# A change to a kernel

A Trainium2 kernel in raw Bass. Each change is traced through the code before it is run; then its result is given, and at the end why.

## The kernel

This version passes the check below. Parts that the changes do not touch are left out, as marked.

~~~python
from contextlib import ExitStack
import concourse.bass as bass
from concourse import mybir
F32 = mybir.dt.float32
BF16 = mybir.dt.bfloat16
ALU = mybir.AluOpType
ACT = mybir.ActivationFunctionType
AX_X = mybir.AxisListType.X
B, C, HW = 64, 3, 96
PS = 16
NP = HW // PS
POS = NP * NP + 1
D = 192
DH2 = D // 2
SH = 5
FEAT = PS * PS * SH * C
HEADS, DH = 12, 16
HH = HEADS // 2
F = 768
FC = F // 128
TOPK = max(1, int(round(0.15 * POS)))
EPS = 1e-5
IB = 16
ITERS = B // IB
UNITS = 2
GI = 3
GROUPS = 3
SLOTS = GI * GROUPS
GT = GI * POS
UT = SLOTS * POS
UR = [min(UT, IB * POS - u * UT) for u in range(UNITS)]
SEL = GI * TOPK
USEL = SEL * GROUPS
HS = HH * SEL
XP = NP * IB
ROWS = PS + 2
MAIN = C * PS * PS
EDGE = 2 * C * PS
WIN = MAIN + 2 * EDGE
KW = MAIN // 128
CH = KW + 2
WCOL = D + 2
CHUNK = [128] * KW + [EDGE, EDGE + 1]
PER = 24
GS = PER // (UNITS * GROUPS)
US = PER // UNITS
TJOBS = 16
TS_ = PER // (TJOBS // 2)
UP = US // FC
def plan(before, after):
    order = []
# ... lines 52 to 62 left out
    turn = [pieces("turn", n) for n in range(TJOBS)]
    patch = [pieces("patch", n) for n in range(UNITS * GROUPS)]
# ... lines 65 to 73 left out
    stages("logits", [patch[0], patch[1]])
    stages("shares flip3", [[], [], patch[2], []])
    stages("context out", [patch[3], [], patch[4], []])
# ... lines 77 to 85 stand in the diff
    x_d, cls_d = A["x"], A["cls_tok"]
    with ExitStack() as ctx:
        def sb(name, shape, dt=F32):
            return ctx.enter_context(nc.sbuf_tensor(name, shape, dt))
        def sem(name):
            return ctx.enter_context(nc.semaphore(name))
        ps = ctx.enter_context(nc.psum_tensor("ps", [128, 8, 512], F32))
        ident = sb("ident", [128, 128])
        ones = sb("ones", [128, 128])
        same = sb("same", [GT, GI, POS])
        before = sb("before", [GT, GI, POS])
        same_sel = sb("same_sel", [GT, GI, TOPK])
        slot_no = sb("slot_no", [GT, GI, TOPK])
        head_mask = sb("head_mask", [DH2, HH, SEL])
        img_of_tok = sb("img_of_tok", [GI, GI, POS], BF16)
        img_of_sel = sb("img_of_sel", [GI, HH, GI, TOPK], BF16)
        other_img = sb("other_img", [GI, GI, POS], BF16)
# ... lines 103 to 119 stand in the diff
        tok_bias = sb("tok_bias", [GT, D])
        w_attn = sb("w_attn", [DH2, 2, 3 * D])
        w_qT = sb("w_qT", [DH2, 2, D])
        w_kT = sb("w_kT", [DH2, 2, D])
        w_qk = sb("w_qk", [DH2, 2, D])
        gcol = sb("gcol", [DH2, 4, 2])
        wz = sb("wz", [DH2 + 1, 2, ZC + 2 * D])
        wz_b = sb("wz_b", [1, ZC + 2 * D])
        wo = sb("wo", [DH2 + 1, 2, D])
# ... lines 129 to 134 stand in the diff
        wins = sb("wins", [XP, NP, WIN + 1])
        wcnt = sb("wcnt", [XP, WIN])
        winT = sb("winT", [128, CH, UNITS, UT])
# ... lines 138 to 150 left out
        eT = per_unit("eT", [DH2 + 1, 2, UT])
        z2T = per_unit("z2T", [DH2 + 1, 2, UT])
        shareT = per_unit("shareT", [GT, 2, UT])
        uT = [shareT[u][0:DH2] for u in range(UNITS)]
        pick = per_unit("pick", [GT, GROUPS, USEL])
        pickT = per_unit("pickT", [USEL, UT])
        zselT = per_unit("zselT", [DH2 + 1, 2, USEL])
# ... lines 158 to 160 left out
        at = probs
        lsc = per_unit("lsc", [HS, 4, 2 * GROUPS])
        prT = [shareT[u][:, :, 0:GROUPS * HS] for u in range(UNITS)]
        ctm = [pr[u][0:DH2].rearrange("p x k -> p (x k)")[:, 0:2 * GROUPS * HS] for u in range(UNITS)]
        ctxT = per_unit("ctxT", [DH2 + 1, 2, USEL])
# ... lines 166 to 173 stand in the diff
            "k_mm k_ev sg_exp sg_add score rank_mm rk1 rk2 rk3 pick_done not_sel sy_done pool_mm al1 al2 al3 mix1 mix2 mix3 "
            "pT_ev zs_mm zs_ev q_mm qb_done l_mm l_max l_nb l_exp l_rcp pr_done prT_mm prT_a prT_d c_mm ctm_done "
            "ctx_done ao_mm ao_ev x_mm hh_done bn3 bn3_agg v3_ready r3_ready z2_done z2T_mm z2T_a z2T_d base1 base2 up_mm gelu_done dn_mm fin_done"
# ... lines 177 to 181 left out
            def wait(self, name, n):
                self.eng.wait_ge(s[name], self.b + n)
# ... lines 184 to 187 left out
            def before(self, name, n=0):
                if self.i is not FIRST:
                    self.wait(name, -n)
        FIRST = 0
        def turns(eng, do):
            def run(i, order):
                for name, k in order:
                    if name in ("up", "down"):
                        tile = i - 1
                    elif name in ("halo", "copy", "squares", "turn", "patch"):
                        tile = i + 1
                    else:
# ... lines 200 to 206 stand in the diff
            run(ITERS - 1, plan(True, False))
            run(ITERS, AFTER_LAST)
        def bank(u, k):
# ... lines 210 to 221 left out
        def pool_bank(u, g, n=D + 1, o=0):
            return bank(u, 0)[0:GT, g * 256 + o:g * 256 + n] if g < 2 else bank(u, 1)[0:GT, o:n]
        def x_bank(u, g):
# ... lines 225 to 252 stand in the diff
                    r0, r1 = max(0, PS * y - 1), min(HW, PS * y + PS + 1)
                    o = r0 - (PS * y - 1)
# ... lines 255 to 260 stand in the diff
                t.wait("main_copied", PER)
                t.wait("edge_copied", PER)
                load_images(i + 1)
# ... lines 264 to 272 left out
        def _(pool):
            g = nc.gpsimd
            done = [0]
            def step(ins):
                done[0] += 1
                ins.then_inc(s["c_pool"], 1)
# ... lines 279 to 345 stand in the diff
                    src = st5[:, :, a * (ROWS - 1), :, :].rearrange("p c w x -> p w c x")
                    g.tensor_copy(w5[:, :, 0, a, :, :], src).then_inc(s["edge_copied"], PER // 4)
                for a in range(2):
# ... lines 349 to 362 stand in the diff
            def sums(t, u):
                rsqrt(t, u, mom[u][:, 3, :], mom[u][:, 4, :], "m_veps", "rp_ready")
            def token(t, u):
                rsqrt(t, u, sc[u][:, 0, :], sc[u][:, 1, :], "v1_ready", "r1_ready")
            def attend(t, u):
# ... lines 368 to 375 left out
            def shares(t, u):
                t.unit("l_rcp", u)
                g.tensor_tensor(pr[u][:], pr[u][:], lsc[u][:, 3, :].rearrange("p (x a) -> p x a", a=1)
                                .broadcast_to((HS, 2 * GROUPS, GT)), ALU.mult).then_inc(s["pr_done"], US)
            def scatter(t, u):
                rsqrt(t, u, sc[u][:, 6, :], sc[u][:, 7, :], "v3_ready", "r3_ready")
                if t.i is not FIRST:
                    pool.wait_ge(s["out_done"], t.i * STORED)
                g.tensor_tensor(base[u][:], h[u][:], hid[u][:], ALU.add).then_inc(s["base1"], US)
# ... lines 385 to 445 stand in the diff
                t.group("tok_mm", u, g)
                if n == 0:
                    t.before("h_done")
                copy(raw[u][:, g, :], spare(n)[0:GT, 0:WCOL], "raw_ev", GS)
            def flip1(t, u):
                t.wait("eT_mm", US * u + US // 2)
# ... lines 452 to 499 left out
            def flip4(t, u):
                t.wait("z2T_mm", US * u + US // 2)
                copy(z2T[u][0:DH2, 0, :], bank(u, 2)[0:DH2, 0:UT], "z2T_a", US)
            def up(t, k):
                u, m = divmod(k, FC)
                t.wait("up_mm", US * u + UP * (m + 1))
# ... lines 506 to 512 stand in the diff
            v = nc.vector
            done = [0]
            def step(ins):
# ... lines 516 to 581 stand in the diff
                t.unit("raw_ev", u)
                v.tensor_scalar(m[:, 0, :], raw[u][:, :, D], 1.0 / FEAT, None, ALU.mult).then_inc(s["m_mu"], US)
                t.unit("m_mu", u)
                v.tensor_tensor(m[:, 1, :], m[:, 0, :], m[:, 0, :], ALU.mult).then_inc(s["m_sq"], US)
                t.unit("m_sq", u)
                v.scalar_tensor_tensor(out=m[:, 2, :], in0=raw[u][:, :, D + 1], scalar=1.0 / FEAT, in1=m[:, 1, :],
                                       op0=ALU.mult, op1=ALU.subtract).then_inc(s["m_var"], US)
# ... lines 589 to 735 left out
            def flip4(t, u):
                t.unit("z2T_mm", u)
                v.tensor_copy(z2T[u][0:DH2, 1, :], bank(u, 1)[0:DH2, 0:UT]).then_inc(s["z2T_d"], US)
            def down(t, k):
                u, g = divmod(k, GROUPS)
                n = real(u, g)
# ... lines 742 to 787 stand in the diff
                        if c == 0:
                            tile.group(done, u, g)
                        last = t.transpose(bank(u, banks[c])[0:DH2, g * GT:(g + 1) * GT],
                                           src[u][:, g, c * DH2:(c + 1) * DH2], ident[0:GT, 0:GT])
                    last.then_inc(s[name], US // 2)
            def turn(tile, n):
                j, half = n // 2, n % 2
                if n == 0:
                    tile.wait("main_copied", PER)
                    tile.wait("edge_copied", PER)
                if j == CH - 1:
                    tile.wait("cnt_used", PER)
                if j > 0:
                    tile.wait("ev_d" if half else "ev_a", TS_ * j)
                elif tile.i is not FIRST:
                    if type(tile.i) is int and tile.i == 1:
                        tile.wait("raw_ev", half * GS - GS)
                    else:
                        pe.wait_ge(s["fin_done"], tile.b - 2 * PER + PER + half * GS - GS)
                for w in range(3):
                    last = t.transpose(spare(half)[0:CHUNK[j], w * XP:(w + 1) * XP],
                                       wins[:, 3 * half + w, sum(CHUNK[:j]):sum(CHUNK[:j + 1])], ident[0:XP, 0:XP])
                last.then_inc(s["tr_d" if half else "tr_a"], TS_)
            def patch(tile, n):
                u, g = divmod(n, GROUPS)
# ... lines 813 to 818 stand in the diff
                    last = t.matmul(spare(n)[0:GT, 0:WCOL], winT[0:CHUNK[j], j, u, g * GT:(g + 1) * GT],
                                    w_eff[0:CHUNK[j], j, :], start=(j == 0), stop=(j == CH - 1))
                last.then_inc(s["tok_mm"], GS)
            def flip1(tile, u):
                to_columns(tile, u, e, "e_done", "eT_mm", (0, 1))
            def uv(tile, u):
# ... lines 825 to 870 left out
                tile.unit("score", u)
# ... lines 872 to 953 left out
            def down(tile, k):
                u, g = divmod(k, GROUPS)
                n = real(u, g)
                if k == 0:
                    tile.wait("gelu_done", PER)
                if k >= 2:
                    tile.wait("fin_done", GS * (k - 1))
                for m in range(FC):
# ... lines 962 to 973 stand in the diff
def kernel(**inputs):
    import numpy as _np
# ... lines 976 to 990 left out
~~~

## The check

Each version is built for the chip and then run in the instruction-level simulator with its race detector on. The run must end, and the outputs must be finite and agree with the reference within bounds. A version can fail by a data race, a semaphore race, a deadlock, NaN or inf, wrong values, a read of memory that it has not written, or a refusal by the build. The simulator fills memory that was never written with NaN and refuses most reads of bytes that still belong to an earlier tile. The race detector takes semaphore waits and drains, with what follows from them, as order. Queue order serves between TensorE's matmuls and transposes, except in the row-tile case below; on another engine it does not order a compute instruction's write after an earlier compute instruction's read, whatever the distance. It also counts as data races, when nothing orders them, two engines on one PSUM bank and 32-partition quadrant, reads included; two matmuls from different row tiles of one tiling mode into one bank and quadrant; and two Pool instructions in which different Q7 cores both read or both write the same 16 partitions, the cores being counted from each operand's start partition. A wait on an engine's compute instruction covers its earlier compute instructions. Most reads of SBUF or PSUM bytes last written under another tensor's name are refused, padding included.

## Change 1, to the kernel above

~~~diff
--- before.py
+++ after.py
@@ -77,9 +77,20 @@
     stages("scatter", [patch[5], []])
     stages("norm3 flip4")
     return order
-BEFORE_FIRST = ([("halo", 0)] + [("copy", n) for n in range(NP)] + [("squares", n) for n in range(NP)]
-                + [("turn", n) for n in range(TJOBS)] + [("patch", n) for n in range(UNITS * GROUPS)])
+def prologue():
+    order = [("halo", 0)] + [("copy", n) for n in range(NP)] + [("attn", 0), ("qk", 0)]
+    for n in range(NP):
+        order += ([("shift", n)] if n < SH else []) + [("squares", n)]
+    for j in range(CH):
+        order += [("turn", 2 * j), ("turn", 2 * j + 1), ("window", j)]
+    order += [("colsum", 0)] + [("patch", n) for n in range(2)] + [("rows", 0)]
+    order += [("patch", n) for n in range(2, 4)] + [("bias", 0)] + [("patch", n) for n in range(4, UNITS * GROUPS)]
+    return order + [("ready", 0)]
 AFTER_LAST = [("up", n) for n in range(UNITS * FC)] + [("down", n) for n in range(UNITS * GROUPS)]
+DIAG = 128 + PS
+BAND = DIAG + PS * PS
+EROW = (C - 1 + C) * PS
+ECOL = (2 * C - 1) * PS + PS // 2
 ZC = 2 * D + 2
 NEG = -1e30
 def vit_tower(nc, A, out):
@@ -103,17 +114,15 @@
         cls_rows = sb("cls_rows", [1, 2, GT])
         minus_half = sb("minus_half", [128, 4])
         counts = sb("counts", [XP, WIN], BF16)
-        px_ok = sb("px_ok", [128, 4])
+        px_ok = sb("px_ok", [128, 2])
         px_sel = sb("px_sel", [128, 2, 8])
         late = sb("late", [128, 5868])
-        w_raw = late[:, 0:SH * 2 * C * D].rearrange("p (s a c d) -> p s a c d", s=SH, a=2, c=C)
+        w_raw = late[:, 0:2 * SH * C * D].rearrange("p (a f d) -> p a f d", a=2, d=D)
         o_p = FC * sum(UR)
         gelu_t = [late[:, FC * sum(UR[:u]):FC * sum(UR[:u + 1])].rearrange("p (m t) -> p m t", m=FC) for u in range(UNITS)]
         proj = [late[0:GT, o_p + u * GROUPS * ZC:o_p + (u + 1) * GROUPS * ZC].rearrange("p (g n) -> p g n", g=GROUPS)
                 for u in range(UNITS)]
-        gb_raw = sb("gb_raw", [128, SH, 2, 2, SH * C])
-        w_edge = sb("w_edge", [EDGE, 2, D])
-        gb_edge = sb("gb_edge", [EDGE, 2, 2])
+        gb_raw = sb("gb_raw", [128, 2, 2, SH * C])
         w_eff = sb("w_eff", [128, CH, WCOL])
         rows1 = sb("rows1", [1, 2, D])
         colsum = sb("colsum", [GT, D])
@@ -129,6 +138,11 @@
         w1 = sb("w1", [DH2 + 1, 2, F])
         w1_b = sb("w1_b", [1, F])
         w2 = sb("w2", [128, FC, D])
+        w2_flat = w2[:].rearrange("p m d -> p (m d)")
+        band = w2_flat[:, 0:BAND]
+        band_left, band_right = [w2_flat[:, BAND + k * 256:BAND + (k + 1) * 256] for k in range(2)]
+        row_sel = sb("row_sel", [128, 2, EROW + EDGE])
+        col_sel = sb("col_sel", [128, 2, ECOL + EDGE])
         bm_all = sb("bm_all", [GT, D])
         bf2_all = sb("bf2_all", [GT, D])
         strips = sb("strips", [XP, C, ROWS, HW])
@@ -166,8 +180,10 @@
         ao = per_unit("ao", [USEL, D])
         base = per_unit("base", [GT, GROUPS, D])
         s = {n: sem(n) for n in (
-            "d_tok d_gb d_edge d_small d_big x_in out_done "
-            "c_pool c_dve c_act c_pe strips_zero raw_zero consts_done w_eff_ready weights_ready "
+            "d_tok0 d_tok1 d_tok2 d_tok3 d_tok4 d_gb d_attn d_small d_big x_in out_done "
+            "c_pool c_dve strips_zero shifts_ready pads_zero consts_done counts_done bands_done biases_zero "
+            "attn_mm attn_ev qk_mm qk_ev beta_mm gamma_done window_mm count_mm window_a window_d count_ev "
+            "colsum_mm colsum_ev token_bias rows_mm bias_mm weights_ready "
             "main_copied edge_copied cnt_ready cnt_used sq_ready tr_a tr_d ev_a ev_d tok_mm m_mu m_sq m_var m_veps "
             "rp_ready m_nmr t1_done h_done bn1 bn1_agg v1_ready r1_ready raw_ev e_done eT_mm eT_a eT_d u_mm u_ev v_mm v_ev s_mm s_max "
             "s_nb at_exp at_sum o_mm h2_done bn2 bn2_agg v2_ready v2b_ready r2_ready z_done hid_done zT_mm zT_a zT_d p_mm p_ev "
@@ -200,7 +216,7 @@
                         tile = i
                     if name in do:
                         do[name](Tile(eng, tile), k)
-            run(-1, BEFORE_FIRST)
+            run(-1, prologue())
             run(0, plan(False, True))
             with eng.Fori(1, ITERS - 1) as i:
                 run(i, plan(True, True))
@@ -225,28 +241,32 @@
             return bank(u, 0)[0:GT, g * 256:g * 256 + D] if g < 2 else bank(u, 1)[0:GT, 0:D]
         def real(u, g):
             return min(GT, UR[u] - GT * g)
-        tok_rows = A["L0_tok_W"].rearrange("(q f) d -> q f d", f=SH * C)
-        gb_rows = [A[n].rearrange("(q f) -> q f", f=SH * C) for n in ("L0_tok_ln_gamma", "L0_tok_ln_beta")]
+        tok_rows = A["L0_tok_W"].rearrange("(a p f) d -> p a f d", a=2, f=SH * C)
         OFF = [0, 1, -1, PS, -PS]
         edges = [
             (0, 0, 3, 0, 1), (0, 1, 4, PS * (PS - 1), 1), (1, 0, 1, 0, PS), (1, 1, 2, PS - 1, PS)]
-        N_TOK, N_EDGE = 2 * SH, len(edges) * C
         attn_w = A["L0_attn_W"].rearrange("u (c p) n -> p (u c) n", c=2)
         out_rows = out.rearrange("b n d -> (b n) d")
         def chunked(name):
             return A[name].rearrange("(c p) n -> p c n", c=2)
         def row(name):
             return A[name].rearrange("(a n) -> a n", a=1)
+        small = [
+            (rows1[:, 0, :], cls_d.rearrange("a b d -> (a b) d")), (rows1[:, 1, :], row("L0_tok_b")),
+            (wz[0:DH2, :, 0:D], chunked("L0_ffn_Wv")), (wz[0:DH2, :, D:2 * D], chunked("L0_ffn_Wm")),
+            (wz[0:DH2, :, 2 * D + 1:ZC], A["L0_ffn_Wr"].rearrange("(c p n) -> p c n", c=2, n=1)),
+            (wz[0:DH2, :, ZC:ZC + D], chunked("L0_ffn_Wk")), (wz[0:DH2, :, ZC + D:], chunked("L0_ffn_Wq")),
+            (w1[0:DH2], chunked("L0_ffn_W1")), (w1_b[:], row("L0_ffn_bf1")),
+            (wz_b[:, 0:D], row("L0_ffn_bv")), (wz_b[:, 2 * D + 1:ZC], A["L0_ffn_br"].rearrange("(a n) -> a n", a=1)),
+            (wz_b[:, ZC:ZC + D], row("L0_ffn_bk")), (wz_b[:, ZC + D:], row("L0_ffn_bq")),
+            (wo[0:DH2], chunked("L0_ffn_Wo")), (wo[DH2:, 0, :], row("L0_ffn_bo")),
+            (bm_all[:], row("L0_ffn_bm").broadcast_to((GT, D))), (bf2_all[:], row("L0_ffn_bf2").broadcast_to((GT, D))),
+        ] + [(gcol[:, k, :], A[n].rearrange("(c p) -> p c", c=2)) for k, n in
+             enumerate(("L0_ffn_g1", "L0_ffn_b1", "L0_ffn_g2", "L0_ffn_b2"))]
         ctx.enter_context(nc.allow_non_contiguous_dma(reason="columns of per-feature factors, a few hundred words"))
         block = ctx.enter_context(nc.Block())
         @block.sync
         def _(sp):
-            sp.wait_ge(s["raw_zero"], 1)
-            for k in range(SH):
-                for a in range(2):
-                    lo, hi = max(0, 128 * a + OFF[k]), min(PS * PS, 128 * (a + 1) + OFF[k])
-                    p0 = lo - 128 * a - OFF[k]
-                    sp.dma_start(w_raw[p0:p0 + hi - lo, k, a], tok_rows[lo:hi, C * k:C * (k + 1), :]).then_inc(s["d_tok"], 16)
             sp.wait_ge(s["strips_zero"], 1)
             def load_images(i):
                 for y in range(NP):
@@ -255,6 +275,16 @@
                     sp.dma_start(strips[IB * y:IB * (y + 1), :, o:o + r1 - r0, :],
                                  x_d[bass.ds(i * IB, IB), :, r0:r1, :]).then_inc(s["x_in"], 16)
             load_images(0)
+            for j, n in enumerate(("L0_tok_ln_gamma", "L0_tok_ln_beta")):
+                sp.dma_start(gb_raw[:, j], A[n].rearrange("(a p f) -> p a f", a=2, f=SH * C)).then_inc(s["d_gb"], 16)
+            sp.dma_start(w_attn[:], attn_w).then_inc(s["d_attn"], 16)
+            for k in range(SH):
+                sp.dma_start(w_raw[:, :, C * k:C * (k + 1)], tok_rows[:, :, C * k:C * (k + 1)]).then_inc(s[f"d_tok{k}"], 16)
+            sp.wait_ge(s["biases_zero"], 1)
+            for dst, src in small:
+                sp.dma_start(dst, src).then_inc(s["d_small"], 16)
+            sp.wait_ge(s["window_mm"], CH)
+            sp.wait_ge(s["count_mm"], 1)
             sp.dma_start(w2[:], A["L0_ffn_W2"].rearrange("(c p) n -> p c n", p=128)).then_inc(s["d_big"], 16)
             with sp.Fori(0, ITERS - 1) as i:
                 t = Tile(sp, i)
@@ -279,67 +309,34 @@
                 pool.wait_ge(s["c_pool"], done[0])
             step(g.memset(strips[:, :, 0, :], 0.0))
             g.memset(strips[:, :, ROWS - 1, :], 0.0).then_inc(s["strips_zero"], 1)
-            step(g.memset(w_raw[:, 1:SH, :], 0.0))
-            g.memset(gb_raw[:], 0.0).then_inc(s["raw_zero"], 1)
-            step(g.memset(ones[:], 1.0))
-            step(g.memset(minus_half[:], -0.5))
             def select(view, src, pattern, base, cm, op, fill=0.0):
                 step(g.affine_select(out=view, in_=src, compare_op=op, fill=fill, base=base,
                                      pattern=pattern, channel_multiplier=cm))
-            def band(view, step_, width, n, inner, src=None):
-                if src is None:
-                    step(g.memset(view, 1.0))
+            def blocks(view, step_, width, n, inner):
+                step(g.memset(view, 1.0))
                 select(view, view, [[-step_, n], *[[0, k] for k in inner]], 0, 1, ALU.is_ge)
                 select(view, view, [[step_, n], *[[0, k] for k in inner]], width - 1, -1, ALU.is_ge)
             step(g.memset(px_sel[:], 1.0))
             select(px_sel[:, 0, :], px_sel[:, 0, :], [[-PS, 8]], -(PS - 1), 1, ALU.not_equal)
             select(px_sel[:, 1, :], px_sel[:, 1, :], [[-PS, 8]], 0, 1, ALU.not_equal)
-            step(g.memset(px_ok[:, 2:4], 1.0))
-            select(px_ok[:, 2:3], px_ok[:, 2:3], [[0, 1]], 128 - PS - 1, -1, ALU.is_ge)
-            select(px_ok[:, 3:4], px_ok[:, 3:4], [[0, 1]], -PS, 1, ALU.is_ge)
+            step(g.memset(band, 0.0))
+            select(band, band, [[-1, BAND]], DIAG, 1, ALU.not_equal, 1.0)
             step(g.memset(ident[:], 0.0))
             select(ident[:], ident[:], [[-1, 128]], 0, 1, ALU.not_equal, 1.0)
-            step(g.memset(counts[:], float(SH)))
-            cm = counts[:, 0:MAIN].rearrange("p (c y x) -> p c y x", c=C, y=PS)
-            step(g.memset(counts[:, MAIN:], 1.0))
-            for q in (0, PS - 1):
-                step(g.memset(cm[:, :, q, :], float(SH - 1)))
-                step(g.memset(cm[:, :, :, q], float(SH - 1)))
-            for q in (0, PS - 1):
-                for r in (0, PS - 1):
-                    step(g.memset(cm[:, :, q, r], float(SH - 2)))
-            step(g.memset(wins[:, 0, MAIN + EDGE:MAIN + EDGE + EDGE // 2], 0.0))
-            step(g.memset(wins[:, NP - 1, MAIN + EDGE + EDGE // 2:WIN], 0.0))
-            step(g.memset(winT[:], 0.0))
-            band(same[:], POS, POS, GI, [POS])
-            step(g.tensor_copy(before[:], same[:]))
-            select(before[:], before[:], [[-POS, GI], [-1, POS]], 0, 1, ALU.is_gt)
-            band(same_sel[:], POS, POS, GI, [TOPK])
-            for j in range(TOPK):
-                step(g.memset(slot_no[:, :, j:j + 1], float(j)))
-            band(head_mask[:], DH, DH, HH, [SEL])
-            step(g.memset(img_of_tok[:], 0.0))
-            select(img_of_tok[:], img_of_tok[:], [[-1, GI], [0, POS]], 0, 1, ALU.not_equal, 1.0)
-            step(g.memset(other_img[:], NEG))
-            select(other_img[:], other_img[:], [[-1, GI], [0, POS]], 0, 1, ALU.not_equal, 0.0)
-            step(g.memset(img_of_sel[:], 0.0))
-            select(img_of_sel[:], img_of_sel[:], [[0, HH], [-1, GI], [0, TOPK]], 0, 1, ALU.not_equal, 1.0)
-            cr = cls_rows[:].rearrange("a k (i q) -> a k i q", i=GI)
-            step(g.memset(cls_rows[:, 0, :], 0.0))
-            step(g.memset(cr[:, 0, :, 0:1], 1.0))
-            step(g.memset(cls_rows[:, 1, :], 1.0))
-            step(g.memset(cr[:, 1, :, 0:1], 0.0))
-            for u in range(UNITS):
-                step(g.memset(pick[u][:], 0.0))
-                step(g.memset(eT[u][DH2:, 0, :], 1.0))
-                step(g.memset(z2T[u][DH2:, 0, :], 1.0))
-                step(g.memset(zselT[u][DH2:, 0, :], 1.0))
-                step(g.memset(ctxT[u][DH2:, 0, :], 1.0))
-            g.memset(w_eff[96:, CH - 1, :], 0.0).then_inc(s["consts_done"], 1)
+            step(g.memset(row_sel[:], 0.0))
+            step(g.memset(col_sel[:], 0.0))
+            for side in range(2):
+                view = row_sel[:, side, EROW:EROW + PS]
+                select(view, view, [[-1, PS]], -side * (128 - PS), 1, ALU.not_equal, 1.0)
+                view = col_sel[:, side, ECOL:ECOL + PS // 2]
+                select(view, view, [[-PS, PS // 2]], -side * (PS - 1), 1, ALU.not_equal, 1.0)
+            g.memset(minus_half[:], -0.5).then_inc(s["shifts_ready"], 1)
             w5 = wins[:, :, MAIN:WIN].rearrange("p w (k a c x) -> p w k a c x", k=2, a=2, c=C)
             st5 = strips[:].rearrange("p c y (w x) -> p c y w x", x=PS)
             def halo(t, _):
                 pool.wait_ge(s["x_in"], (t.i + 1) * (16 * NP))
+                if t.i is FIRST:
+                    pool.wait_ge(s["pads_zero"], 4)
                 t.before("tr_a")
                 t.before("tr_d")
                 for a in range(2):
@@ -349,14 +346,6 @@
                     x0 = PS - 1 if a == 0 else PS
                     src = strips[:, :, 1:PS + 1, x0:x0 + PS * (NP - 2) + 1:PS].rearrange("p c y w -> p w c y")
                     g.tensor_copy(w5[:, 1 - a:NP - a, 1, a, :, :], src).then_inc(s["edge_copied"], PER // 4)
-            def squares(t, w):
-                t.wait("edge_copied", PER)
-                t.wait("main_copied", GS * (w + 1))
-                if w > 0:
-                    t.wait("cnt_used", GS * w)
-                else:
-                    t.before("cnt_used")
-                g.tensor_tensor(wcnt[:], wins[:, w, 0:WIN], counts[:], ALU.mult).then_inc(s["cnt_ready"], GS)
             def rsqrt(t, u, src, dst, name, ready):
                 t.unit(name, u)
                 g.tensor_tensor(dst, src, minus_half[0:GT, 0:GROUPS], ALU.pow).then_inc(s[ready], US)
@@ -385,61 +374,66 @@
                 t.unit("base1", u)
                 g.tensor_tensor(base[u][:], base[u][:], bf2_all[:].rearrange("p (a d) -> p a d", a=1)
                                 .broadcast_to((GT, GROUPS, D)), ALU.add).then_inc(s["base2"], US)
-            turns(pool, dict(halo=halo, squares=squares, sums=sums, token=token, attend=attend, pool=pool_,
+            def constants(t, _):
+                for a in range(1, 1 + UNITS):
+                    u = a - 1
+                    step(g.memset(pick[u][:], 0.0))
+                    step(g.memset(eT[u][DH2:, 0, :], 1.0))
+                    step(g.memset(z2T[u][DH2:, 0, :], 1.0))
+                    step(g.memset(zselT[u][DH2:, 0, :], 1.0))
+                    step(g.memset(ctxT[u][DH2:, 0, :], 1.0))
+                blocks(same[:], POS, POS, GI, [POS])
+                step(g.tensor_copy(before[:], same[:]))
+                select(before[:], before[:], [[-POS, GI], [-1, POS]], 0, 1, ALU.is_gt)
+                blocks(same_sel[:], POS, POS, GI, [TOPK])
+                for j in range(TOPK):
+                    step(g.memset(slot_no[:, :, j:j + 1], float(j)))
+                blocks(head_mask[:], DH, DH, HH, [SEL])
+                step(g.memset(img_of_tok[:], 0.0))
+                select(img_of_tok[:], img_of_tok[:], [[-1, GI], [0, POS]], 0, 1, ALU.not_equal, 1.0)
+                step(g.memset(other_img[:], NEG))
+                select(other_img[:], other_img[:], [[-1, GI], [0, POS]], 0, 1, ALU.not_equal, 0.0)
+                step(g.memset(img_of_sel[:], 0.0))
+                select(img_of_sel[:], img_of_sel[:], [[0, HH], [-1, GI], [0, TOPK]], 0, 1, ALU.not_equal, 1.0)
+                cr = cls_rows[:].rearrange("a k (i q) -> a k i q", i=GI)
+                step(g.memset(cls_rows[:, 0, :], 0.0))
+                step(g.memset(cr[:, 0, :, 0:1], 1.0))
+                step(g.memset(cls_rows[:, 1, :], 1.0))
+                g.memset(cr[:, 1, :, 0:1], 0.0).then_inc(s["consts_done"], 1)
+            turns(pool, dict(attn=constants, halo=halo, sums=sums, token=token, attend=attend, pool=pool_,
                              shares=shares, scatter=scatter))
-        N_SMALL = 20
         @block.scalar
         def _(act):
             a_ = nc.scalar
-            act.wait_ge(s["raw_zero"], 1)
-            for k in range(SH):
-                for a in range(2):
-                    lo, hi = max(0, 128 * a + OFF[k]), min(PS * PS, 128 * (a + 1) + OFF[k])
-                    p0 = lo - 128 * a - OFF[k]
-                    for j in range(2):
-                        act.dma_start(gb_raw[p0:p0 + hi - lo, k, j, a, :], gb_rows[j][lo:hi, :]).then_inc(s["d_gb"], 16)
-            for q, side, k, first, stp in edges:
-                for c in range(C):
-                    p0 = side * (EDGE // 2) + c * PS
-                    src = tok_rows[first:first + stp * (PS - 1) + 1:stp, C * k + c, :]
-                    act.dma_start(w_edge[p0:p0 + PS, q, :], src).then_inc(s["d_edge"], 16)
-                    for j in range(2):
-                        act.dma_start(gb_edge[p0:p0 + PS, q, j:j + 1],
-                                      gb_rows[j][first:first + stp * (PS - 1) + 1:stp, C * k + c:C * k + c + 1]
-                                      ).then_inc(s["d_edge"], 16)
-            small = [
-                (rows1[:, 0, :], cls_d.rearrange("a b d -> (a b) d")), (rows1[:, 1, :], row("L0_tok_b")),
-                (w_attn[:], attn_w),
-                (wz[0:DH2, :, 0:D], chunked("L0_ffn_Wv")), (wz[0:DH2, :, D:2 * D], chunked("L0_ffn_Wm")),
-                (wz[0:DH2, :, 2 * D + 1:ZC], A["L0_ffn_Wr"].rearrange("(c p n) -> p c n", c=2, n=1)),
-                (wz[0:DH2, :, ZC:ZC + D], chunked("L0_ffn_Wk")), (wz[0:DH2, :, ZC + D:], chunked("L0_ffn_Wq")),
-                (wo[0:DH2], chunked("L0_ffn_Wo")), (wo[DH2:, 0, :], row("L0_ffn_bo")),
-                (w1[0:DH2], chunked("L0_ffn_W1")), (w1_b[:], row("L0_ffn_bf1")),
-                (bm_all[:], row("L0_ffn_bm").broadcast_to((GT, D))), (bf2_all[:], row("L0_ffn_bf2").broadcast_to((GT, D))),
-            ] + [(gcol[:, k, :], A[n].rearrange("(c p) -> p c", c=2)) for k, n in
-                 enumerate(("L0_ffn_g1", "L0_ffn_b1", "L0_ffn_g2", "L0_ffn_b2"))]
-            act.wait_ge(s["c_dve"], 1)
-            small += [(wz_b[:, 0:D], row("L0_ffn_bv")), (wz_b[:, 2 * D + 1:ZC], A["L0_ffn_br"].rearrange("(a n) -> a n", a=1)
-                       if len(A["L0_ffn_br"].shape) else A["L0_ffn_br"]),
-                      (wz_b[:, ZC:ZC + D], row("L0_ffn_bk")), (wz_b[:, ZC + D:], row("L0_ffn_bq"))]
-            assert len(small) == N_SMALL + 2
-            for dst, src in small:
-                act.dma_start(dst, src).then_inc(s["d_small"], 16)
             def copy(dst, src, name, n, scale=1.0):
                 a_.activation(dst, src, ACT.Copy, scale=scale).then_inc(s[name], n)
-            def window(t, w):
+            def copy_window(t, w):
                 if w == 0:
                     act.wait_ge(s["x_in"], (t.i + 1) * (16 * NP))
                     t.before("tr_a")
                     t.before("tr_d")
                 copy(wins[:, w, 0:MAIN].rearrange("p (c y x) -> p c y x", c=C, y=PS),
                      strips[:, :, 1:PS + 1, PS * w:PS * (w + 1)], "main_copied", GS)
+            def squares(t, w):
+                if w == 0:
+                    t.wait("edge_copied", PER)
+                t.wait("main_copied", GS * (w + 1))
+                if w > 0:
+                    t.wait("cnt_used", GS * w)
+                else:
+                    t.before("cnt_used")
+                a_.activation(wcnt[:], wins[:, w, 0:WIN], ACT.Square).then_inc(s["cnt_ready"], GS)
+            def window(t, j):
+                if j in (3, 7):
+                    t_ = j // 2
+                    act.wait_ge(s["window_mm"], j + 1)
+                    n = 128 if j < KW else EDGE
+                    copy(w_eff[0:n, j - 1:j + 1, 0:D], ps[0:n, t_, 0:2 * D].rearrange("p (c n) -> p c n", c=2), "window_a", 1)
             def turn(t, n):
                 j, half = n // 2, n % 2
                 t.wait("tr_d" if half else "tr_a", TS_ * (j + 1))
                 if n == 0:
                     t.before("tok_mm")
-                    act.wait_ge(s["consts_done"], 1)
                 copy(win_dst(j, half), win_src(j, half), "ev_d" if half else "ev_a", TS_)
             def patch(t, n):
                 u, g = divmod(n, GROUPS)
@@ -506,7 +500,9 @@
                 if k == 0:
                     t.before("dn_mm")
                 a_.activation(gelu_t[u][:, m, :], spare(m)[:, 0:UR[u]], ACT.Gelu).then_inc(s["gelu_done"], UP)
-            turns(act, dict(copy=window, turn=turn, patch=patch, flip1=flip1, uv=uv, score=score, weigh=weigh, flip2=flip2,
+            def ready(t, _):
+                act.wait_ge(s["weights_ready"], 1)
+            turns(act, dict(copy=copy_window, squares=squares, window=window, ready=ready, turn=turn, patch=patch, flip1=flip1, uv=uv, score=score, weigh=weigh, flip2=flip2,
                             project=project, router=router, pick=pick_, logits=logits, flip3=flip3, out=out_, flip4=flip4, up=up))
         @block.vector
         def _(dve):
@@ -516,66 +512,78 @@
                 done[0] += 1
                 ins.then_inc(s["c_dve"], 1)
                 dve.wait_ge(s["c_dve"], done[0])
+            v.memset(wins[:, 0, MAIN + EDGE:MAIN + EDGE + EDGE // 2], 0.0).then_inc(s["pads_zero"], 1)
+            v.memset(wins[:, NP - 1, MAIN + EDGE + EDGE // 2:WIN], 0.0).then_inc(s["pads_zero"], 1)
+            wt = winT[:].rearrange("p j u t -> p j (u t)")
+            v.memset(wt[:, :, 0:IB * POS:POS], 0.0).then_inc(s["pads_zero"], 1)
+            v.memset(wt[:, :, IB * POS:], 0.0).then_inc(s["pads_zero"], 1)
             step(v.memset(wz_b[:], 0.0))
             step(v.memset(wz_b[:, 2 * D:2 * D + 1], 1.0))
-            step(v.memset(wz[0:DH2, :, 2 * D:2 * D + 1], 0.0))
-            dve.wait_ge(s["consts_done"], 1)
-            step(v.tensor_reduce(px_ok[:, 0:1], px_sel[:, 0, :], AX_X, ALU.min))
-            step(v.tensor_reduce(px_ok[:, 1:2], px_sel[:, 1, :], AX_X, ALU.min))
-            dve.wait_ge(s["d_gb"], 16 * 4 * SH)
-            for k in (1, 2):
-                view = gb_raw[:, k].rearrange("p j a f -> p (j a f)")
-                step(v.tensor_scalar(view, view, px_ok[:, k - 1:k], None, ALU.mult))
-            for a in range(2):
-                cnt = w_eff[:, a, D:D + 1]
-                step(v.tensor_scalar(cnt, px_ok[:, 0:1], px_ok[:, 1:2], 2.0, ALU.add, ALU.add))
-                step(v.tensor_scalar(cnt, cnt, px_ok[:, 3 - a:4 - a], None, ALU.add))
-                for c in range(1, C):
-                    step(v.tensor_copy(w_eff[:, 2 * c + a, D:D + 1], cnt))
+            v.memset(wz[0:DH2, :, 2 * D:2 * D + 1], 0.0).then_inc(s["biases_zero"], 1)
+            cm = counts[:, 0:MAIN].rearrange("p (c y x) -> p c y x", c=C, y=PS)
+            inner, sides = slice(1, PS - 1), slice(0, PS, PS - 1)
+            for ys, xs, n in ((inner, inner, SH), (inner, sides, SH - 1), (sides, inner, SH - 1), (sides, sides, SH - 2)):
+                v.memset(cm[:, :, ys, xs], float(n)).then_inc(s["counts_done"], 1)
+            v.memset(counts[:, MAIN:], 1.0).then_inc(s["counts_done"], 1)
+            step(v.memset(ones[:], 1.0))
             step(v.memset(w_eff[:, 0:KW, D + 1:], 0.0))
+            step(v.memset(w_eff[96:, CH - 1, :], 0.0))
             step(v.memset(w_eff[0:EDGE, KW:, D:D + 1], 1.0))
             step(v.memset(w_eff[0:EDGE, KW:, D + 1:], 0.0))
             step(v.memset(w_eff[EDGE:EDGE + 1, CH - 1, D + 1:], 1.0))
-            dve.wait_ge(s["d_tok"], 16 * N_TOK)
-            dve.wait_ge(s["d_edge"], 16 * 3 * N_EDGE)
-            for k in range(SH):
-                for c in range(C):
-                    for a in range(2):
-                        dst, gam = w_eff[:, 2 * c + a, 0:D], gb_raw[:, k, 0, a, C * k + c:C * k + c + 1]
-                        if k == 0:
-                            ins = v.tensor_scalar(dst, w_raw[:, k, a, c], gam, None, ALU.mult)
-                        else:
-                            ins = v.scalar_tensor_tensor(out=dst, in0=w_raw[:, k, a, c], scalar=gam, in1=dst,
-                                                         op0=ALU.mult, op1=ALU.add)
-                        done[0] += 1
-                        ins.then_inc(s["c_dve"], 1)
-                dve.wait_ge(s["c_dve"], done[0])
-            for q in range(2):
-                step(v.tensor_scalar(w_eff[0:EDGE, KW + q, 0:D], w_edge[:, q, :], gb_edge[:, q, 0:1], None, ALU.mult))
-            v.memset(lsc[0][:, 0, :], 0.0).then_inc(s["w_eff_ready"], 1)
-            for k, dst in ((0, w_qT), (1, w_kT)):
-                dve.wait_ge(s["c_pe"], 1 + k)
-                step(v.tensor_copy(dst[:], ps[0:DH2, 6 + k, 0:2 * D].rearrange("p (c n) -> p c n", c=2)))
-            dve.wait_ge(s["c_pe"], 3)
-            step(v.tensor_copy(w_qk[:], ps[0:DH2, 5, 0:2 * D].rearrange("p (c n) -> p c n", c=2)))
-            dve.wait_ge(s["c_pe"], 4)
-            step(v.tensor_tensor(wz[DH2:, 0, 0:ZC], ps[0:1, 0, 0:ZC], wz_b[:, 0:ZC], ALU.add))
-            step(v.tensor_tensor(wz[DH2:, 0, ZC:], ps[0:1, 1, 0:2 * D], wz_b[:, ZC:], ALU.add))
-            for j in range(2):
-                step(v.tensor_tensor(w1[DH2:, 0, j * 384:(j + 1) * 384], ps[0:1, 2 + j, 0:384], w1_b[:, j * 384:(j + 1) * 384], ALU.add))
-            for c in range(2):
-                step(v.tensor_scalar(wz[0:DH2, c, :], wz[0:DH2, c, :], gcol[:, 0, c:c + 1], None, ALU.mult))
-                step(v.tensor_scalar(w1[0:DH2, c, :], w1[0:DH2, c, :], gcol[:, 2, c:c + 1], None, ALU.mult))
-            dve.wait_ge(s["c_pe"], 5)
-            step(v.tensor_copy(colsum[:], ps[0:GT, 4, 0:D]))
-            step(v.tensor_tensor(rows1[:, 1, :], ps[0:1, 4, 256:256 + D], rows1[:, 1, :], ALU.add))
-            dve.wait_ge(s["c_pe"], 6)
-            v.tensor_copy(tok_bias[:], ps[0:GT, 5, 0:D]).then_inc(s["weights_ready"], 1)
-            dve.wait_ge(s["weights_ready"], 1)
+            dve.wait_ge(s["shifts_ready"], 1)
+            step(v.tensor_reduce(px_ok[:, 0:1], px_sel[:, 0, :], AX_X, ALU.min))
+            step(v.tensor_reduce(px_ok[:, 1:2], px_sel[:, 1, :], AX_X, ALU.min))
+            v.tensor_scalar(band_left, band[:, DIAG + 1 - 128:DIAG + 1 + 128], px_ok[:, 1:2], None, ALU.mult)\
+                .then_inc(s["bands_done"], 1)
+            v.tensor_scalar(band_right, band[:, DIAG - 1:DIAG - 1 + 256], px_ok[:, 0:1], None, ALU.mult)\
+                .then_inc(s["bands_done"], 1)
+            def attn(t, _):
+                for k, dst in ((0, w_qT), (1, w_kT)):
+                    dve.wait_ge(s["attn_mm"], 1 + k)
+                    v.tensor_copy(dst[:], ps[0:DH2, k, 0:2 * D].rearrange("p (c n) -> p c n", c=2)).then_inc(s["attn_ev"], 1)
+            def qk(t, _):
+                dve.wait_ge(s["qk_mm"], 1)
+                v.tensor_copy(w_qk[:], ps[0:DH2, 2, 0:2 * D].rearrange("p (c n) -> p c n", c=2)).then_inc(s["qk_ev"], 1)
+            def shift(t, k):
+                dve.wait_ge(s["beta_mm"], k + 1)
+                view = w_raw[:, :, C * k:C * (k + 1)]
+                gam = gb_raw[:, 0, :, C * k:C * (k + 1)].rearrange("p a (f n) -> p a f n", n=1).broadcast_to((128, 2, C, D))
+                v.tensor_tensor(view, view, gam, ALU.mult).then_inc(s["gamma_done"], 1)
+            def window(t, j):
+                if j in (1, 5):
+                    dve.wait_ge(s["window_mm"], j + 1)
+                    v.tensor_copy(w_eff[:, j - 1:j + 1, 0:D], ps[:, j // 2, 0:2 * D].rearrange("p (c n) -> p c n", c=2))\
+                        .then_inc(s["window_d"], 1)
+                if j == 0:
+                    dve.wait_ge(s["count_mm"], 1)
+                    v.tensor_copy(w_eff[:, 0:KW, D].rearrange("p (c a) -> p c a", c=C),
+                                  ps[:, 4, 0:2].rearrange("p (b a) -> p b a", b=1).broadcast_to((128, C, 2))).then_inc(s["count_ev"], 1)
+            def colsum_(t, _):
+                dve.wait_ge(s["colsum_mm"], 1)
+                v.tensor_copy(colsum[:], ps[0:GT, 5, 0:D]).then_inc(s["colsum_ev"], 1)
+                dve.wait_ge(s["d_small"], 16 * len(small))
+                v.tensor_tensor(rows1[:, 1, :], ps[0:1, 5, 256:256 + D], rows1[:, 1, :], ALU.add).then_inc(s["token_bias"], 1)
+            def rows(t, _):
+                dve.wait_ge(s["rows_mm"], 1)
+                step(v.tensor_tensor(wz[DH2:, 0, 0:ZC], ps[0:1, 0, 0:ZC], wz_b[:, 0:ZC], ALU.add))
+                step(v.tensor_tensor(wz[DH2:, 0, ZC:], ps[0:1, 1, 0:2 * D], wz_b[:, ZC:], ALU.add))
+                for j in range(2):
+                    step(v.tensor_tensor(w1[DH2:, 0, j * 384:(j + 1) * 384], ps[0:1, 2 + j, 0:384], w1_b[:, j * 384:(j + 1) * 384], ALU.add))
+                for c in range(2):
+                    step(v.tensor_scalar(wz[0:DH2, c, :], wz[0:DH2, c, :], gcol[:, 0, c:c + 1], None, ALU.mult))
+                    step(v.tensor_scalar(w1[0:DH2, c, :], w1[0:DH2, c, :], gcol[:, 2, c:c + 1], None, ALU.mult))
+            def bias(t, _):
+                dve.wait_ge(s["bias_mm"], 1)
+                v.tensor_copy(tok_bias[:], ps[0:GT, 4, 0:D]).then_inc(s["weights_ready"], 1)
+            def ready(t, _):
+                dve.wait_ge(s["weights_ready"], 1)
+                dve.wait_ge(s["consts_done"], 1)
             def squares(t, w):
                 t.wait("cnt_ready", GS * (w + 1))
-                t.wait("main_copied", PER)
-                v.tensor_tensor_reduce(wcnt[:], wcnt[:], wins[:, w, 0:WIN], 1.0, 0.0, ALU.mult, ALU.add,
+                if t.i is FIRST and w == 0:
+                    dve.wait_ge(s["counts_done"], 5)
+                v.tensor_tensor_reduce(wcnt[:], wcnt[:], counts[:], 1.0, 0.0, ALU.mult, ALU.add,
                                        wins[:, w, WIN:WIN + 1]).then_inc(s["cnt_used"], GS)
             def sums(t, u):
                 m = mom[u]
@@ -742,46 +750,105 @@
                 t.group("dn_mm", u, g)
                 t.unit("base2", u)
                 v.tensor_tensor(base[u][0:n, g, :], spare(k)[0:n, 0:D], base[u][0:n, g, :], ALU.add).then_inc(s["fin_done"], GS)
-            turns(dve, dict(squares=squares, sums=sums, token=token, norm1=norm1, flip1=flip1, score=score, weigh=weigh,
+            turns(dve, dict(attn=attn, qk=qk, shift=shift, window=window, colsum=colsum_, rows=rows, bias=bias, ready=ready,
+                            squares=squares, sums=sums, token=token, norm1=norm1, flip1=flip1, score=score, weigh=weigh,
                             attend=attend, norm2=norm2, flip2=flip2, router=router, rank=rank, pool=pool_, query=query,
                             logits=logits, shares=shares, flip3=flip3, context=context, scatter=scatter, norm3=norm3,
                             flip4=flip4, down=down))
         @block.tensor
         def _(pe):
             t = nc.tensor
-            pe.wait_ge(s["consts_done"], 1)
-            pe.wait_ge(s["d_small"], 16 * (N_SMALL + 2))
-            for k in range(2):
-                for c in range(2):
-                    for m in range(2):
-                        last = t.transpose(ps[0:DH2, 6 + k, m * D + c * DH2:m * D + (c + 1) * DH2],
-                                           w_attn[:, c, k * D + m * DH2:k * D + (m + 1) * DH2], ident[0:DH2, 0:DH2])
-                last.then_inc(s["c_pe"], 1)
-            pe.wait_ge(s["c_dve"], SETUP_QK)
-            for m in range(2):
-                for c in range(2):
-                    last = t.matmul(ps[0:DH2, 5, m * D:(m + 1) * D], w_qT[:, c, m * DH2:(m + 1) * DH2], w_kT[:, c, :],
-                                    start=(c == 0), stop=(c == 1))
-            last.then_inc(s["c_pe"], 1)
-            for j, (src, k, lo, hi) in enumerate(((wz, 1, 0, ZC), (wz, 1, ZC, ZC + 2 * D), (w1, 3, 0, 384), (w1, 3, 384, 768))):
-                for c in range(2):
-                    last = t.matmul(ps[0:1, j, 0:hi - lo], gcol[:, k, c:c + 1], src[0:DH2, c, lo:hi], start=(c == 0), stop=(c == 1))
-            last.then_inc(s["c_pe"], 1)
-            pe.wait_ge(s["w_eff_ready"], 1)
-            for j in range(CH):
-                n = min(CHUNK[j], 128) if j < KW else EDGE
-                t.matmul(ps[0:GT, 4, 0:D], ones[0:n, 0:GT], w_eff[0:n, j, 0:D], start=(j == 0), stop=(j == CH - 1))
-            pieces = [(gb_raw[:, k, 1, a, C * k + c:C * k + c + 1], w_raw[:, k, a, c]) for k in range(SH) for c in range(C)
-                      for a in range(2)] + [(gb_edge[:, q, 1:2], w_edge[:, q, :]) for q in range(2)]
-            for j, (bet, w) in enumerate(pieces):
-                last = t.matmul(ps[0:1, 4, 256:256 + D], bet, w, start=(j == 0), stop=(j == len(pieces) - 1))
-            last.then_inc(s["c_pe"], 1)
-            pe.wait_ge(s["c_dve"], SETUP_ROWS)
-            for j in range(2):
-                last = t.matmul(ps[0:GT, 5, 0:D], cls_rows[:, j, :], rows1[:, j, :], start=(j == 0), stop=(j == 1))
-            last.then_inc(s["c_pe"], 1)
-            pe.wait_ge(s["weights_ready"], 1)
-            pe.wait_ge(s["d_big"], 16)
+            def attn(tile, _):
+                pe.wait_ge(s["shifts_ready"], 1)
+                pe.wait_ge(s["d_attn"], 16)
+                for k in range(2):
+                    for c in range(2):
+                        for m in range(2):
+                            last = t.transpose(ps[0:DH2, k, m * D + c * DH2:m * D + (c + 1) * DH2],
+                                               w_attn[:, c, k * D + m * DH2:k * D + (m + 1) * DH2], ident[0:DH2, 0:DH2])
+                    last.then_inc(s["attn_mm"], 1)
+            def qk(tile, _):
+                pe.wait_ge(s["attn_ev"], 2)
+                for m in range(2):
+                    for c in range(2):
+                        last = t.matmul(ps[0:DH2, 2, m * D:(m + 1) * D], w_qT[:, c, m * DH2:(m + 1) * DH2], w_kT[:, c, :],
+                                        start=(c == 0), stop=(c == 1))
+                last.then_inc(s["qk_mm"], 1)
+            def shift(tile, k):
+                if k == 0:
+                    pe.wait_ge(s["d_gb"], 32)
+                pe.wait_ge(s[f"d_tok{k}"], 16)
+                for f in range(C * k, C * (k + 1)):
+                    for a in range(2):
+                        last = t.matmul(ps[0:1, 5, 256:256 + D], gb_raw[:, 1, a, f:f + 1], w_raw[:, a, f, :],
+                                        start=(f == 0 and a == 0), stop=(f == SH * C - 1 and a == 1))
+                last.then_inc(s["beta_mm"], 1)
+            def moves(k, a):
+                for half in range(2):
+                    by = OFF[k] + 128 * (a - half)
+                    if abs(by) >= 128:
+                        continue
+                    if k == 1:
+                        yield half, band_left[:, by - 1 + 128:by - 1 + 256]
+                    elif k == 2:
+                        yield half, band_right[:, by + 1:by + 1 + 128]
+                    else:
+                        yield half, band[:, DIAG + by:DIAG + by + 128]
+            def window(tile, j):
+                if j == 0:
+                    pe.wait_ge(s["gamma_done"], SH)
+                    pe.wait_ge(s["bands_done"], 2)
+                    pe.wait_ge(s["qk_ev"], 1)
+                    for a in range(2):
+                        mats = [m for k in range(SH) for _, m in moves(k, a)]
+                        for n, m in enumerate(mats):
+                            last = t.matmul(ps[:, 4, a:a + 1], m, ones[:, 0:1], start=(n == 0), stop=(n == len(mats) - 1))
+                    last.then_inc(s["count_mm"], 1)
+                o = ps[:, j // 2, (j % 2) * D:(j % 2 + 1) * D]
+                if j < KW:
+                    c, a = divmod(j, 2)
+                    terms = [(m, w_raw[:, half, C * k + c, :]) for k in range(SH) for half, m in moves(k, a)]
+                else:
+                    o = o[0:EDGE]
+                    terms = []
+                    for q, side, k, first, stp in edges:
+                        if q != j - KW:
+                            continue
+                        for c in range(C):
+                            at_ = side * (EDGE // 2) + c * PS
+                            if q == 1:
+                                for half in range(2):
+                                    lo = ECOL - at_ - half * (PS // 2)
+                                    terms.append((col_sel[:, side, lo:lo + EDGE], w_raw[:, half, C * k + c, :]))
+                            else:
+                                lo = EROW - at_
+                                terms.append((row_sel[:, side, lo:lo + EDGE], w_raw[:, side, C * k + c, :]))
+                for n, (m, w) in enumerate(terms):
+                    last = t.matmul(o, m, w, start=(n == 0), stop=(n == len(terms) - 1))
+                last.then_inc(s["window_mm"], 1)
+            def colsum_(tile, _):
+                pe.wait_ge(s["window_a"], 2)
+                pe.wait_ge(s["window_d"], 2)
+                pe.wait_ge(s["count_ev"], 1)
+                for j in range(CH):
+                    n = min(CHUNK[j], 128) if j < KW else EDGE
+                    last = t.matmul(ps[0:GT, 5, 0:D], ones[0:n, 0:GT], w_eff[0:n, j, 0:D], start=(j == 0), stop=(j == CH - 1))
+                last.then_inc(s["colsum_mm"], 1)
+            def rows(tile, _):
+                pe.wait_ge(s["d_small"], 16 * len(small))
+                for j, (src, k, lo, hi) in enumerate(((wz, 1, 0, ZC), (wz, 1, ZC, ZC + 2 * D), (w1, 3, 0, 384), (w1, 3, 384, 768))):
+                    for c in range(2):
+                        last = t.matmul(ps[0:1, j, 0:hi - lo], gcol[:, k, c:c + 1], src[0:DH2, c, lo:hi], start=(c == 0), stop=(c == 1))
+                last.then_inc(s["rows_mm"], 1)
+            def bias(tile, _):
+                pe.wait_ge(s["token_bias"], 1)
+                pe.wait_ge(s["consts_done"], 1)
+                for j in range(2):
+                    last = t.matmul(ps[0:GT, 4, 0:D], cls_rows[:, j, :], rows1[:, j, :], start=(j == 0), stop=(j == 1))
+                last.then_inc(s["bias_mm"], 1)
+            def ready(tile, _):
+                pe.wait_ge(s["weights_ready"], 1)
+                pe.wait_ge(s["d_big"], 16)
             def to_columns(tile, u, src, done, name, banks):
                 for c in range(2):
                     for g in range(GROUPS):
@@ -813,6 +880,8 @@
                 if n == 0:
                     tile.wait("ev_a", PER)
                     tile.wait("ev_d", PER)
+                if tile.i is FIRST and n == 0:
+                    pe.wait_ge(s["pads_zero"], 4)
                 if n >= 2:
                     tile.wait("raw_ev", GS * (n - 1))
                 for j in range(CH):
@@ -962,12 +1031,9 @@
                     last = t.matmul(spare(k)[0:n, 0:D], gelu_t[u][:, m, g * GT:g * GT + n], w2[:, m, :],
                                     start=(m == 0), stop=(m == FC - 1))
                 last.then_inc(s["dn_mm"], GS)
-            turns(pe, dict(turn=turn, patch=patch, flip1=flip1, uv=uv, score=score, attend=attend, flip2=flip2, project=project,
+            turns(pe, dict(attn=attn, qk=qk, shift=shift, window=window, colsum=colsum_, rows=rows, bias=bias, ready=ready, turn=turn, patch=patch, flip1=flip1, uv=uv, score=score, attend=attend, flip2=flip2, project=project,
                            rank=rank, pool=pool_, pick=pick_, query=query, logits=logits, flip3=flip3, context=context,
                            out=out_, scatter=scatter, flip4=flip4, up=up, down=down))
-SETUP_COUNTS = 3 + 2 + 2 + 2 * (2 + (C - 1)) + 4
-SETUP_QK = SETUP_COUNTS + SH * C * 2 + 2 + 2
-SETUP_ROWS = SETUP_QK + 1 + 4 + 4 + 2
 _INS = ['x', 'cls_tok', 'L0_tok_ln_gamma', 'L0_tok_ln_beta', 'L0_tok_W', 'L0_tok_b', 'L0_attn_W', 'L0_ffn_g1', 'L0_ffn_b1',
         'L0_ffn_g2', 'L0_ffn_b2', 'L0_ffn_Wr', 'L0_ffn_br', 'L0_ffn_Wq', 'L0_ffn_bq', 'L0_ffn_Wk', 'L0_ffn_bk', 'L0_ffn_Wv',
         'L0_ffn_bv', 'L0_ffn_Wo', 'L0_ffn_bo', 'L0_ffn_Wm', 'L0_ffn_bm', 'L0_ffn_W1', 'L0_ffn_bf1', 'L0_ffn_W2', 'L0_ffn_bf2']
~~~

### Trace

1. The diff, in order.
- `prologue()` replaces `BEFORE_FIRST`; new constants DIAG=144, BAND=400, EROW=80, ECOL=88.
- `px_ok` narrows to 2 columns; `w_raw` becomes [p, a, f, d] in `late`; `gb_raw` shrinks; `w_edge` and `gb_edge` go; `band*` are views of `w2`; `row_sel` and `col_sel` are new.
- Semaphores are renamed and added.
- SP takes all loads; `w2` waits for `window_mm` and `count_mm`.
- Pool builds shift matrices first and the other constants after `halo`; `squares` moves to ACT.
- ACT loses its DMAs and gains `squares`, `window`, `ready`.
- DVE does the pads, `counts`, `bands`, gamma products and evacuations; `squares` now multiplies by `counts`.
- PE setup becomes `attn`, `qk`, `shift`, `window`, `colsum_`, `rows`, `bias`, `ready`.

2. Ranges of the views. `w2_flat` has 6*192=1152 columns; `band` takes 0:400, `band_left` 400:656, `band_right` 656:912. `row_sel` is 80+96=176 wide, and `lo = EROW - at_` runs 80 down to 0. `col_sel` is 184 wide; `lo` runs from 88 to 88-80-8=0. `w_raw` takes 5760 of 5868 columns. All slices fit.

3. Do the shift matrices give the old values? `band` holds 1 where column = 144+p. As stationary operand `band[:, DIAG+by:...]` gives out[m] = w[m+by]. For a=0, k=3: half 0 has by=16, half 1 has by=-112, columns 160:288 and 32:160. For k=1: by=1 reads `band_left` 128:256, by=-127 reads 0:128; the base column 17 gives 144+by both times. For k=2: by=-1 reads `band_right` 0:128, by=127 reads 128:256; base 143 agrees.

4. Mask sides. The old code masked the destination: k=1 where p%16==15, meaning source%16==0. `band_left` is scaled per source row by `px_ok[:, 1:2]`, which is 0 at p%16==0. `band_right` uses `px_ok[:, 0:1]`, 0 at p%16==15, the source of destination%16==0. These match. The count is the same matrices times `ones`, so row borders drop out because no source row exists.

5. Edge selectors. `row_sel` side 1 has its 1 at p=112+j, with `w_raw` half 1: pixel 240+j, as `first=240`. `col_sel` has p=16j+15*side, landing at m=at_+8*half+j, pixel 16(8*half+j)+15*side. Both match `edges`.

6. Beta and gamma. PE multiplies raw weights for `shift` k and increments `beta_mm`; DVE waits `beta_mm >= k+1` before the in-place product. The DMA of `d_tok{k}` and both `d_gb` transfers (32) are waited by PE, so DVE inherits them. `gam` has three free dims (2, 3, 192 with step 0), the three that the Trainium skill's VectorE operand page names for `tensor_tensor`. Window 0 waits `gamma_done` 5.

7. PSUM banks. `attn` uses 0 and 1, `qk` 2, beta 5 (columns 256:448), counts 4, windows j//2 = 0..3. Could window 0 overwrite an unread transpose? `qk_ev >= 1` comes from DVE after both `attn_ev` copies. DVE reads bank 0 after `window_mm` 2, while PE is on bank 1; ACT reads bank 1 after 4; DVE bank 2 after 6; ACT bank 3 after 8. `rows` rewrites 0..3 only after `window_a` 2 and `window_d` 2, waited in `colsum_`.

8. Start flags. The Trainium skill's PSUM page says `first_mm` clears bits, not data, over the bank's written quadrants. `colsum_` starts in bank 5 after beta has ended, count a=1 starts after a=0 ended, and window j odd after j even. No open partial sum is cut. The body's `spare` banks are in left-out lines; the passing setup's sequence and the alternation in `patch` do not settle them beyond a pair.

9. `w_eff` bytes. D columns of chunks 0..5 come from bank copies, D from the count copy, D+1 from a memset. Chunks 6 and 7 have rows 0:96 from ACT and D=1, D+1=0. Row 96 of chunk 7 is zeroed then D+1 set to 1. `patch` reads 97 rows there, all written. DVE memsets precede `window_d`.

10. Is `winT` now read unwritten? Pads are columns 0, 37, ..., 555 and 592:666; turns fill the 36 patch tokens of each image (the exact `win_dst` is left out). PE patch 0 waits `pads_zero` 4. The removed ACT `consts_done` wait is replaced: Pool `halo` waits `pads_zero`, then `edge_copied`, PE turn, `tr_a`, ACT.

11. `squares`, first trip: ACT waits `edge_copied` 24 and `main_copied` 4, writes `wcnt`, `cnt_ready` 4. DVE waits it and `counts_done` 5 and writes column WIN. At w=1 ACT waits `cnt_used` 4; at w=5, 20. PE turn 14 waits 24. In a middle tile, column WIN is rewritten after ACT's copies, which waited for the former `tr_a` and `tr_d`. ACT's next copy over its earlier read of `wins` is ordered by PE's `cnt_used` wait. x² times count equals the old product. Were `copy` after `squares` in the left-out plan lines, ACT would block itself; the printed prologue has copies first, and nothing printed shows the contrary.

12. Prologue deadlock? PE `shift` needs only DMAs. SP waits `biases_zero`, set by DVE before any DVE wait, then issues 21 small loads; only `w2` waits `window_mm` 8. PE asks for `d_big` only in `ready`, after all windows. ACT window 3 waits 4, PE's entry at the same place. No cycle.

13. `w2` overwriting `band`: PE reads end at `window_mm` 8 and `count_mm` 1; DVE reads precede `bands_done`, which PE waited. The tensor name is the same.

14. Same-engine reads. `colsum_ev` has no printed waiter, but DVE's `weights_ready` wait in `ready` is later and covers it. `minus_half` carries only `shifts_ready`; later Pool `step` waits cover it before `rsqrt`. `token_bias` is waited by PE. ACT's `ready` covers `consts_done` through PE `bias`, and also the reuse of `late` by `gelu_t` and `proj`.

15. Space: +2880 bytes for selectors, -960, -1536, -16 and -8 elsewhere: +360 bytes. The total cannot be formed from printed lines. The `L0_ffn_br` guard on an empty shape is gone; its declared shape is in left-out lines, so that stays open.

16. Weighing: no fault follows from the printed lines. The riskiest new access is the `w2` load over `band`, closed by `sp.wait_ge(s["window_mm"], CH)` and `sp.wait_ge(s["count_mm"], 1)`. The residue is the unseen shape and space total. The forecast is that the version passes.

Verdict before the run: it passes the check (chance of passing: 79 in 100).

### Result

The version passed the check.

## Why change 1 passed

A near version failed with a data race:

~~~text
PsumBankConflict: PSUM bank conflict (core 0): PE WRITE(ps) and the earlier PE WRITE(ps) both use PSUM bank 3, partitions 0-31, and nothing orders them: the earlier instruction is PE instruction #143 and engine PE is only synchronized with PE instructions through #127. PSUM collision: two Tensor Engine matmuls from different row tiles (stationary operands at SBUF partitions 0 and 96, tiling mode 32x128) write the same PSUM bank quadrant (partitions 0-95 and 0-95) without ordering. The PE array runs different row tiles of one tiling mode concurrently; on trn2 this is NRT error 1004 (PSUM_COLLISION) at 4 or more fp32 columns per matmul and silently wrong sums at 1-2 columns.
[cut]
~~~

From that version to this one:

~~~diff
--- before.py
+++ after.py
@@ -90,5 +90,5 @@
 DIAG = 128 + PS
 BAND = DIAG + PS * PS
-EROW = 2 * PS
+EROW = (C - 1 + C) * PS
 ECOL = (2 * C - 1) * PS + PS // 2
 ZC = 2 * D + 2
@@ -142,5 +142,5 @@
         band = w2_flat[:, 0:BAND]
         band_left, band_right = [w2_flat[:, BAND + k * 256:BAND + (k + 1) * 256] for k in range(2)]
-        row_sel = w2_flat[:, BAND + 512:BAND + 512 + EROW + EDGE]
+        row_sel = sb("row_sel", [128, 2, EROW + EDGE])
         col_sel = sb("col_sel", [128, 2, ECOL + EDGE])
         bm_all = sb("bm_all", [GT, D])
@@ -324,8 +324,9 @@
             step(g.memset(ident[:], 0.0))
             select(ident[:], ident[:], [[-1, 128]], 0, 1, ALU.not_equal, 1.0)
-            step(g.memset(row_sel, 0.0))
-            select(row_sel[:, EROW:EROW + PS], row_sel[:, EROW:EROW + PS], [[-1, PS]], PS - 128, 1, ALU.not_equal, 1.0)
+            step(g.memset(row_sel[:], 0.0))
             step(g.memset(col_sel[:], 0.0))
             for side in range(2):
+                view = row_sel[:, side, EROW:EROW + PS]
+                select(view, view, [[-1, PS]], -side * (128 - PS), 1, ALU.not_equal, 1.0)
                 view = col_sel[:, side, ECOL:ECOL + PS // 2]
                 select(view, view, [[-PS, PS // 2]], -side * (PS - 1), 1, ALU.not_equal, 1.0)
@@ -820,9 +821,7 @@
                                     lo = ECOL - at_ - half * (PS // 2)
                                     terms.append((col_sel[:, side, lo:lo + EDGE], w_raw[:, half, C * k + c, :]))
-                            elif side == 0:
-                                terms.append((band[0:PS, DIAG - at_:DIAG - at_ + EDGE], w_raw[0:PS, 0, C * k + c, :]))
                             else:
-                                lo = EROW - (at_ - EDGE // 2)
-                                terms.append((row_sel[96:, lo:lo + EDGE], w_raw[96:, 1, C * k + c, :]))
+                                lo = EROW - at_
+                                terms.append((row_sel[:, side, lo:lo + EDGE], w_raw[:, side, C * k + c, :]))
                 for n, (m, w) in enumerate(terms):
                     last = t.matmul(o, m, w, start=(n == 0), stop=(n == len(terms) - 1))
~~~

The easiest place to break was window 6, the first edge chunk, which PE accumulates into bank 3. For `q == 0` its three `side` 0 terms are followed by its three `side` 1 terms. The near version fed side 0 from `band[0:PS, ...]` with `w_raw[0:PS, 0, ...]`, 16 partitions starting at 0. Side 1 came from `row_sel[96:, ...]`, 32 partitions starting at 96. The message names these: stationary operands at partitions 0 and 96, tiling mode 32x128, both writing partitions 0-95 of bank 3.

The deciding rule comes from the message and from the Trainium skill's PSUM page: different row tiles of one tiling mode may not access one PSUM bank and quadrant at the same time, and software must order them. One accumulation group on one queue does not supply that order.

This version uses `row_sel[:, side, lo:lo + EDGE]` with `w_raw[:, side, C * k + c, :]`. Both operands span 128 partitions starting at 0, so the group has no second row tile. The unused rows multiply zeros: `row_sel` is memset to 0.0 and gets a 1 only where p = j + side * 112. `EROW` of 80 leaves room for every shift from `at_` 0 to 80, and the separate tensor gives each side its own selector. The sum is therefore unchanged while the collision disappears.

On a chip. No chip run of this version is shown, and a pass in the simulator leaves that open.

The trace in hindsight. The forecast was right. Step 5 came closest: it proved that `row_sel` and `col_sel` pick the right pixels, but it never asked which PE row tiles the terms occupy. Step 7 tracked bank 3 between engines only, and step 8 only start flags. The near version's risk was thus never named.

Step 12 is false in "set by DVE before any DVE wait": the two preceding `step` calls each wait on `c_dve`, for 1 and 2. DVE's own increments meet both, so the conclusion stands.

Steps 8, 10, 11 and 15 leaned on left-out lines. The pass settles, in the build and the simulator, the `spare` banks, the plan order, the shape of `L0_ffn_br` and the space total.

To carry over. When matmuls over partial partition ranges accumulate in one PSUM bank and quadrant, compare the start partitions and heights of their stationary operands. Different row tiles of one tiling mode need an order that the queue does not give.
